# A change to a kernel

A Trainium2 kernel in raw Bass. Each change is traced through the code before it is run; then its result is given, and at the end why.

## The inputs

From the reference program:

~~~python
kernel_name = 'mk_rec_standalone_d1_rec_r8_199663'
_drawn_inputs = setup_inputs
def setup_inputs(seed: int=0):
    np.random.seed(seed)
    _w = jnp.asarray
    def _rec_inputs():
        import jax
        import jax.numpy as jnp
        _rk = jax.random.key(seed)
        r_input_data = jax.random.uniform(jax.random.fold_in(_rk, 1), (1024, 12500), jnp.float32, 0.0, 1)
        return r_input_data
    r_input_data = _rec_inputs()
    def _L0_rec_setup():
        import jax, jax.numpy as jnp
        import numpy as np
        B, N_DIMS, EMBED_DIM = (1024, 12500, 16)
        H1, H2 = (128, 64)
        def _xavier(key, shape):
            fan_in, fan_out = (shape[-1], shape[-2] if len(shape) > 1 else shape[-1])
            lim = jnp.sqrt(6.0 / (fan_in + fan_out)).astype(jnp.float32)
            return jax.random.uniform(key, shape, jnp.float32, -lim, lim)
        key = jax.random.key(seed)
        ks = jax.random.split(key, 9)
        input_data = jax.random.uniform(ks[0], (B, N_DIMS), jnp.float32)
        W_lin = _xavier(ks[1], (1, N_DIMS))
        b_lin = jnp.zeros((1,), jnp.float32)
        factors = _xavier(ks[2], (N_DIMS, EMBED_DIM))
        W1 = _xavier(ks[3], (H1, EMBED_DIM))
        b1 = jnp.zeros((H1,), jnp.float32)
        W2 = _xavier(ks[4], (H2, H1))
        b2 = jnp.zeros((H2,), jnp.float32)
        W3 = _xavier(ks[5], (1, H2))
        b3 = jnp.zeros((1,), jnp.float32)
        return {'input_data': input_data, 'W_lin': W_lin, 'b_lin': b_lin, 'factors': factors, 'W1': W1, 'b1': b1, 'W2': W2, 'b2': b2, 'W3': W3, 'b3': b3}
    _L0_rec_all = _L0_rec_setup()
    _L0_rec_in = {k: v for k, v in _L0_rec_all.items() if k in ('W_lin', 'b_lin', 'factors', 'W1', 'b1', 'W2', 'b2', 'W3', 'b3')}
    del _L0_rec_all
    return {'r_input_data': r_input_data, 'L0_rec_W_lin': _L0_rec_in['W_lin'], 'L0_rec_b_lin': _L0_rec_in['b_lin'], 'L0_rec_factors': _L0_rec_in['factors'], 'L0_rec_W1': _L0_rec_in['W1'], 'L0_rec_b1': _L0_rec_in['b1'], 'L0_rec_W2': _L0_rec_in['W2'], 'L0_rec_b2': _L0_rec_in['b2'], 'L0_rec_W3': _L0_rec_in['W3'], 'L0_rec_b3': _L0_rec_in['b3']}
def setup_inputs(seed=0):
    import zlib
    import numpy as np
    out = dict(_drawn_inputs(seed))
    spreads = {'L0_rec_b1': (0.0, 2.0), 'L0_rec_b2': (0.0, 2.0)}
    factors = {'L0_rec_W2': 4.11,
     'r_input_data': 2.809,
     'L0_rec_W_lin': 8.0,
     'L0_rec_factors': 3.77,
     'L0_rec_W1': 4.883}
    for name, (base, spread) in spreads.items():
        noise = np.random.default_rng([zlib.crc32(name.encode()), seed]).standard_normal(out[name].shape)
        drawn = base * np.exp(spread * noise) if base else spread * noise
        out[name] = jnp.asarray(drawn.astype(out[name].dtype))
    for name, factor in factors.items():
        out[name] = (out[name] * factor).astype(out[name].dtype)
    return out
~~~

## The kernel

This version passes the check below. Lines that stand in the diff are not repeated here, as marked.

~~~python
from contextlib import ExitStack
import concourse.bass as bass
from concourse import mybir
ALU = mybir.AluOpType
ACT = mybir.ActivationFunctionType
AX = mybir.AxisListType
F32 = mybir.dt.float32
BF16 = mybir.dt.bfloat16
# ... lines 9 to 44 stand in the diff
        def bank(name):
            return ctx.enter_context(nc.psum_tensor(name, [P, HALF], F32))
# ... lines 47 to 105 stand in the diff
        p_h2_done = sem("p_h2_done")
        h2a_ready = sem("h2a_ready")
        h2b_ready = sem("h2b_ready")
# ... lines 109 to 212 stand in the diff
                    nc.scalar.copy(lin[:, h, u, :], p_lin[h][:, u * QUART:(u + 1) * QUART]).then_inc(lin_ready, 1)
            def layer1(h):
                act.wait_ge(p_h1_done, 2 * h + 1)
                nc.scalar.activation(h1[:, h, 0, :], p_h1[0][:, 0:QUART], ACT.Relu,
# ... lines 217 to 389 stand in the diff
                    if h == 1:
# ... lines 391 to 396 stand in the diff
                        pe.wait_ge(h2a_ready if u == 0 else h2b_ready, 1)
                    pe.wait_ge(h1a_ready if u == 0 else h1b_ready, h + 1)
# ... lines 399 to 460 stand in the diff
    import concourse.bacc as bacc
# ... lines 462 to 485 stand in the diff
    fm_kernel(nc, *args, out)
    r = run_bass_kernel_spmd(nc, [{f"in_{name}": a for name, a in arrays.items()}], core_ids=[0])
    return r.results[0]["out_y"]
~~~

## The check

Each version is built for the chip and then run in the instruction-level simulator with its race detector on. The run must end, and the outputs must be finite and agree with the reference within bounds. A version can fail by a data race, a semaphore race, a deadlock, NaN or inf, wrong values, a read of memory that it has not written, or a refusal by the build. The simulator fills memory that was never written with NaN and refuses most reads of bytes that still belong to an earlier tile.

## Change 1, to the kernel above

~~~diff
--- before.py
+++ after.py
@@ -9,36 +9,40 @@
 B, N, EMB = 1024, 12500, 16
 H1, H2 = 128, 64
 P = 128
-CHUNKS = 2
-RING = 8
-GROUPS = (N - P) // (P * CHUNKS)
-ROUNDS = GROUPS // RING
-LAST = N - P - GROUPS * P * CHUNKS
-assert ROUNDS * RING == GROUPS and 0 < LAST <= P and RING % 4 == 0
 LIN = EMB + 1
 WC = LIN + 1
+REST = N % P
+CHUNKS = 4
+RING = 4
+SQ = 2
+GROUPS = 22
+ROUNDS = GROUPS // RING
+PART = GROUPS - ROUNDS * RING
+ENDS = (N - REST) // P - 1 - GROUPS * CHUNKS
+W_END = 1 + GROUPS * CHUNKS
+W_ALL = W_END + ENDS
+assert ENDS == 8 and RING % SQ == 0
 HALF = B // 2
 QUART = HALF // 2
 EIGHTH = QUART // 2
-SQ = 4
-END = 4
-DVE_PER_PAIR = 2 * CHUNKS - 1
+PIECES = ((0, 0, 4), (0, 4, 4), (1, 0, 4), (1, 4, 2), (1, 6, 1), (1, 7, 1))
 C_W1 = 0
 C_W2 = C_W1 + H1
 C_B1 = C_W2 + H2
 C_B2 = C_B1 + 1
 C_W3 = C_B2 + 1
-C_BLIN = C_W3 + 2
+C_BLIN = C_W3 + 1
 C_B3 = C_BLIN + 1
 C_SX = C_B3 + 1
 C_SE = C_SX + 1
-C_ONE = C_SE + 1
-C_ALL = C_ONE + 1
-def fm_kernel(nc, xT, w_all, w_last, params, out):
+C_ROW = C_SE + 1
+C_ALL = C_ROW + 4
+ADDS = CHUNKS - 1
+def fm_kernel(nc, xT, x_end, w_all, w_last, params, out):
     x_first = xT[0:P, :]
-    x_groups = xT[P:P + GROUPS * P * CHUNKS, :].rearrange("(g p c) b -> g p (c b)", p=P, c=CHUNKS)
-    x_last = xT[N - LAST:N, :]
-    out_rows = out.rearrange("(h t b) -> t h b", h=2, t=4)
+    x_rest = xT[P:P + REST, :]
+    x_groups = xT[P + REST:, :].rearrange("(g p c) b -> g p (c b)", p=P, c=CHUNKS)
+    out_rows = out.rearrange("(h t b) -> h t b", h=2, t=4)
     with ExitStack() as ctx:
         def sb(name, shape, dt=F32):
             return ctx.enter_context(nc.sbuf_tensor(name, shape, dt))
@@ -47,59 +51,59 @@
         def sem(name):
             return ctx.enter_context(nc.semaphore(name))
         xf = sb("xf", [P, B])
+        xl = sb("xl", [P, B])
         xr = sb("xr", [P, RING, CHUNKS, B])
-        xl = sb("xl", [P, B])
-        w = sb("w", [P, 1 + GROUPS * CHUNKS, WC])
-        wl = sb("wl", [P, WC])
+        xe = sb("xe", [P, 2, ENDS, HALF])
+        w = sb("w", [P, W_ALL, LIN])
+        s_all = sb("s_all", [P, W_ALL])
+        wl = sb("wl", [P, LIN])
+        sl = sb("sl", [P, 1])
         wr = sb("wr", [P, RING, CHUNKS, WC])
-        fsq = sb("fsq", [P, 1 + GROUPS * CHUNKS, EMB])
+        fsq = sb("fsq", [P, W_ALL, EMB])
         fsql = sb("fsql", [P, EMB])
         sq = sb("sq", [P, SQ, CHUNKS, B])
         sqf = sb("sqf", [P, B])
+        sql = sb("sql", [P, B])
         acc = sb("acc", [P, B])
-        prod = sb("prod", [P, B])
         pr = sb("pr", [P, C_ALL])
         bias = sb("bias", [P, 1])
         zero = sb("zero", [P, HALF], BF16)
+        ones = sb("ones", [P, 1])
         lin = sb("lin", [P, 2, 2, QUART])
-        sqs = sb("sqs", [P, 2, HALF])
         h1 = sb("h1", [P, 2, 2, QUART])
-        h2 = sb("h2", [P, 2, 2, QUART])
-        gsq = sb("gsq", [P, QUART])
-        z = sb("z", [P, QUART])
-        sg = sb("sg", [P, QUART])
-        y = sb("y", [P, QUART])
+        h2 = sb("h2", [P, 2, QUART])
+        gsq = sb("gsq", [P, 2, EIGHTH])
+        sg = sb("sg", [P, 2, EIGHTH])
+        y = sb("y", [P, 2, EIGHTH])
         warm = sb("warm", [P, 1])
         p_lin = [bank("p_lin0"), bank("p_lin1")]
-        p_sq = bank("p_sq")
+        p_tot = [bank("p_tot0"), bank("p_tot1")]
         p_h1 = [bank("p_h10"), bank("p_h11")]
         p_h2 = bank("p_h2")
-        p_tot = bank("p_tot")
         p_es = bank("p_es")
         first_landed = sem("first_landed")
+        rest_landed = sem("rest_landed")
         x_landed = [sem(f"x_landed{s}") for s in range(RING)]
-        end_landed = [[sem(f"end_landed{i}{h}") for h in range(2)] for i in range(END)]
-        last_landed = [sem("last_landed0"), sem("last_landed1")]
+        end_landed = [sem(f"end_landed{i}") for i in range(len(PIECES))]
         w_landed = sem("w_landed")
         wl_landed = sem("wl_landed")
         pr_landed = sem("pr_landed")
         y_stored = sem("y_stored")
         zero_set = sem("zero_set")
-        acc_set = sem("acc_set")
-        pads_set = sem("pads_set")
+        ones_set = sem("ones_set")
         fsq_ready = sem("fsq_ready")
         s_ready = sem("s_ready")
         bias_ready = sem("bias_ready")
         wr_ready = sem("wr_ready")
         squared = sem("squared")
-        sqf_ready = sem("sqf_ready")
+        first_squared = sem("first_squared")
         added = sem("added")
         lin_used = sem("lin_used")
         sq_used = sem("sq_used")
-        prod_ready = sem("prod_ready")
+        end_squared = sem("end_squared")
+        product_ready = sem("product_ready")
         p_lin_done = sem("p_lin_done")
         lin_ready = sem("lin_ready")
-        sqs_ready = sem("sqs_ready")
         p_h1_done = sem("p_h1_done")
         h1a_ready = sem("h1a_ready")
         h1b_ready = sem("h1b_ready")
@@ -109,104 +113,106 @@
         p_es_done = sem("p_es_done")
         gsq_ready = sem("gsq_ready")
         p_tot_done = sem("p_tot_done")
-        z_ready = sem("z_ready")
         sg_ready = sem("sg_ready")
         y_ready = sem("y_ready")
         block = ctx.enter_context(nc.Block())
         def group(r, s):
             return RING * r + s
-        def pair(r, s):
-            return (RING // 2) * r + s // 2
-        def squares_by(r, s, c):
-            return CHUNKS * group(r, s) + c + 1
-        def adds_by(r, s):
-            return 1 + DVE_PER_PAIR * pair(r, s) + (CHUNKS if s % 2 == 0 else DVE_PER_PAIR)
-        BODY = RING - END
-        SQUARES = squares_by(ROUNDS - 1, BODY - 1, CHUNKS - 1)
-        ADDS = adds_by(ROUNDS - 1, BODY - 1)
-        PAIRS = pair(ROUNDS - 1, BODY - 1) + 1
-        def unit(i, h):
-            return h * END + i
-        def adds_with(i, h):
-            return ADDS + min(unit(i, h) + 1, 2 * END - 1)
+        def adds_by(g, c):
+            return 2 + ADDS * g + c + 1
         def half(h):
             return slice(h * HALF, (h + 1) * HALF)
+        def end_sq(h, c, n):
+            return sq[:, h].rearrange("p c b -> p (c b)")[:, c * HALF:(c + n) * HALF]
+        def by_vector(n):
+            return 1 if n > 1 else 0
         @block.sync
         def _(sp):
             sp.dma_start(xf[:, :], x_first).then_inc(first_landed, 16)
+            sp.dma_start(xl[0:REST, :], x_rest).then_inc(rest_landed, 16)
             for s in range(RING):
                 sp.dma_start(xr[:, s].rearrange("p c b -> p (c b)"), x_groups[s]).then_inc(x_landed[s], 16)
-            def free(r, s):
+            def load(r, s):
                 sp.wait_ge(lin_used, group(r - 1, s) + 1)
-                sp.wait_ge(squared, squares_by(r - 1, s, CHUNKS - 1))
-            def load(r, s):
-                free(r, s)
+                sp.wait_ge(squared, 2 * group(r - 1, s) + 2)
                 sp.dma_start(xr[:, s].rearrange("p c b -> p (c b)"),
                              x_groups[bass.ds(group(r, s), 1)].rearrange("g p n -> (g p) n")
                              ).then_inc(x_landed[s], 16)
-            with sp.Fori(1, ROUNDS - 1) as r:
+            with sp.Fori(1, ROUNDS) as r:
                 for s in range(RING):
                     load(r, s)
-            for s in range(BODY):
-                load(ROUNDS - 1, s)
+            for s in range(PART):
+                load(ROUNDS, s)
+            at = 0
+            for i, (h, c, n) in enumerate(PIECES):
+                rows = x_end[at:at + P * n * HALF].rearrange("(p m) -> p m", p=P)
+                sp.dma_start(xe[:, h, c:c + n, :].rearrange("p c b -> p (c b)"), rows).then_inc(end_landed[i], 16)
+                at += P * n * HALF
             for h in range(2):
-                for i in range(END):
-                    if h == 0:
-                        free(ROUNDS - 1, BODY + i)
-                    x_chunks = x_groups[GROUPS - END + i].rearrange("p (c b) -> p c b", c=CHUNKS)
-                    sp.dma_start(xr[:, BODY + i, :, half(h)], x_chunks[:, :, half(h)]).then_inc(end_landed[i][h], 16)
-                sp.dma_start(xl[0:LAST, half(h)], x_last[:, half(h)]).then_inc(last_landed[h], 16)
-            sp.wait_ge(y_ready, 1)
-            sp.dma_start(out_rows, y[0:P:32, :].rearrange("t (h b) -> t h b", h=2)).then_inc(y_stored, 16)
-            sp.wait_ge(y_stored, 16)
+                sp.wait_ge(y_ready, h + 1)
+                sp.dma_start(out_rows[h], y[0:P:32, h, :]).then_inc(y_stored, 16)
+            sp.wait_ge(y_stored, 32)
         @block.gpsimd
         def _(pool):
             def place(r, s):
-                nc.gpsimd.tensor_copy(
-                    wr[:, s].rearrange("p c k -> p (c k)"),
-                    w[:, bass.ds(1 + CHUNKS * group(r, s), CHUNKS), :].rearrange("p c k -> p (c k)")
-                ).then_inc(wr_ready, 1)
-            pool.wait_ge(s_ready, 1)
+                at = 1 + CHUNKS * group(r, s)
+                nc.gpsimd.tensor_copy(wr[:, s, :, 0:LIN], w[:, bass.ds(at, CHUNKS), :]).then_inc(wr_ready, 1)
+                if type(r) is int and group(r, s) == 0:
+                    pool.wait_ge(s_ready, 1)
+                else:
+                    if type(r) is not int or r > 0:
+                        pool.wait_ge(sq_used, group(r - 1, s) + 1)
+                        pool.wait_ge(added, adds_by(group(r - 1, s), ADDS - 1))
+                nc.gpsimd.tensor_copy(wr[:, s, :, LIN:WC].rearrange("p c k -> p (c k)"),
+                                      s_all[:, bass.ds(at, CHUNKS)]).then_inc(wr_ready, 1)
+            pool.wait_ge(w_landed, 16)
             for s in range(RING):
                 place(0, s)
+            def replace(r, s):
+                pool.wait_ge(lin_used, group(r - 1, s) + 1)
+                place(r, s)
             with pool.Fori(1, ROUNDS) as r:
                 for s in range(RING):
-                    pool.wait_ge(lin_used, group(r - 1, s) + 1)
-                    if s % 2 == 1:
-                        pool.wait_ge(sq_used, pair(r - 1, s) + 1)
-                    pool.wait_ge(added, adds_by(r - 1, s))
-                    place(r, s)
+                    replace(r, s)
+            for s in range(PART):
+                replace(ROUNDS, s)
         @block.scalar
         def _(act):
             act.dma_start(w[:, :, :].rearrange("p c k -> p (c k)"), w_all).then_inc(w_landed, 16)
-            act.dma_start(wl[0:LAST, :], w_last).then_inc(wl_landed, 16)
+            act.dma_start(wl[0:REST, :], w_last).then_inc(wl_landed, 16)
             act.dma_start(pr[:, :], params).then_inc(pr_landed, 16)
             act.wait_ge(zero_set, 1)
             nc.scalar.activation(warm[:, :], zero[:, 0:1], ACT.Sigmoid)
             act.wait_ge(first_landed, 16)
-            nc.scalar.activation(sqf[:, :], xf[:, :], ACT.Square).then_inc(sqf_ready, 1)
+            nc.scalar.activation(sqf[:, :], xf[:, :], ACT.Square).then_inc(first_squared, 1)
+            act.wait_ge(rest_landed, 16)
+            nc.scalar.activation(sql[0:REST, :], xl[0:REST, :], ACT.Square).then_inc(first_squared, 1)
             def square(r, s):
+                g = group(r, s)
                 act.wait_ge(x_landed[s], 16 * (r + 1))
-                if type(r) is not int or group(r, s) >= SQ:
-                    act.wait_ge(added, adds_by(r, s - SQ))
-                    if s % 2 == 1:
-                        act.wait_ge(sq_used, pair(r, s - SQ) + 1)
-                for c in range(CHUNKS):
-                    nc.scalar.activation(sq[:, s % SQ, c, :], xr[:, s, c, :], ACT.Square).then_inc(squared, 1)
+                if type(r) is not int or g >= SQ:
+                    act.wait_ge(added, adds_by(g - SQ, ADDS - 1))
+                    act.wait_ge(sq_used, g - SQ + 1)
+                for c in range(0, CHUNKS, 2):
+                    nc.scalar.activation(sq[:, s % SQ, c:c + 2, :], xr[:, s, c:c + 2, :],
+                                         ACT.Square).then_inc(squared, 1)
             for s in range(RING):
                 square(0, s)
-            with act.Fori(1, ROUNDS - 1) as r:
+            with act.Fori(1, ROUNDS) as r:
                 for s in range(RING):
                     square(r, s)
-            for s in range(BODY):
-                square(ROUNDS - 1, s)
-            def square_half(i, h):
-                s = BODY + i
-                act.wait_ge(end_landed[i][h], 16)
-                if h == 0:
-                    act.wait_ge(added, adds_by(ROUNDS - 1, s - SQ))
-                    act.wait_ge(sq_used, pair(ROUNDS - 1, s - SQ) + s % 2)
-                nc.scalar.activation(sq[:, s % SQ, :, half(h)], xr[:, s, :, half(h)], ACT.Square).then_inc(squared, 1)
+            for s in range(PART):
+                square(ROUNDS, s)
+            def square_end(i):
+                h, c, n = PIECES[i]
+                n -= by_vector(n)
+                act.wait_ge(end_landed[i], 16)
+                if c == 0:
+                    g = GROUPS - SQ + h
+                    act.wait_ge(added, adds_by(g, ADDS - 1))
+                    act.wait_ge(sq_used, g + 1)
+                nc.scalar.activation(end_sq(h, c, n), xe[:, h, c:c + n, :].rearrange("p c b -> p (c b)"),
+                                     ACT.Square).then_inc(end_squared, 1)
             def copy_lin(h):
                 act.wait_ge(p_lin_done, h + 1)
                 for u in range(2):
@@ -217,173 +223,167 @@
                                      bias=pr[:, C_B1:C_B1 + 1]).then_inc(h1a_ready, 1)
             def layer2(h):
                 act.wait_ge(p_h2_done, 2 * h + 1)
-                nc.scalar.activation(h2[0:H2, h, 0, :], p_h2[0:H2, 0:QUART], ACT.Relu,
+                nc.scalar.activation(h2[0:H2, h, :], p_h2[0:H2, 0:QUART], ACT.Relu,
                                      bias=pr[0:H2, C_B2:C_B2 + 1]).then_inc(h2a_ready, 1)
-            for i in range(END):
-                square_half(i, 0)
+            def embedding_square(h):
+                act.wait_ge(p_es_done, h + 1)
+                nc.scalar.activation(gsq[:, h, :], p_es[:, 0:EIGHTH], ACT.Square).then_inc(gsq_ready, 1)
+            def sigmoid(h):
+                act.wait_ge(p_tot_done, h + 1)
+                nc.scalar.activation(sg[:, h, :], p_tot[h][:, 0:EIGHTH], ACT.Sigmoid,
+                                     bias=bias[:, :]).then_inc(sg_ready, 1)
+            square_end(0)
+            square_end(1)
             copy_lin(0)
             act.wait_ge(pr_landed, 16)
-            square_half(0, 1)
+            square_end(2)
             layer1(0)
-            square_half(1, 1)
-            square_half(2, 1)
-            act.wait_ge(pads_set, 1)
+            embedding_square(0)
+            square_end(3)
             layer2(0)
-            square_half(3, 1)
+            square_end(4)
+            act.wait_ge(bias_ready, 1)
+            sigmoid(0)
             copy_lin(1)
             layer1(1)
-            act.wait_ge(p_es_done, 1)
-            nc.scalar.activation(gsq[:, :], p_es[:, 0:QUART], ACT.Square).then_inc(gsq_ready, 1)
+            embedding_square(1)
             layer2(1)
-            act.wait_ge(bias_ready, 1)
-            act.wait_ge(z_ready, 1)
-            nc.scalar.activation(sg[:, :], z[:, :], ACT.Sigmoid, bias=bias[:, :]).then_inc(sg_ready, 1)
+            sigmoid(1)
         @block.vector
         def _(dve):
             nc.vector.memset(zero[:, :], 0.0).then_inc(zero_set, 1)
-            nc.vector.memset(acc[:, :], 0.0).then_inc(acc_set, 1)
-            nc.vector.memset(h2[:, :, :, :], 0.0).then_inc(pads_set, 1)
-            nc.vector.memset(sqs[:, :, :], 0.0).then_inc(pads_set, 1)
+            nc.vector.memset(ones[:, :], 1.0).then_inc(ones_set, 1)
             dve.wait_ge(w_landed, 16)
             nc.vector.scalar_tensor_tensor(fsq[:, :, :], w[:, :, 0:EMB], -0.5, w[:, :, 0:EMB],
                                            ALU.mult, ALU.mult).then_inc(fsq_ready, 1)
             dve.wait_ge(wl_landed, 16)
-            nc.vector.scalar_tensor_tensor(fsql[0:LAST, :], wl[0:LAST, 0:EMB], -0.5, wl[0:LAST, 0:EMB],
+            nc.vector.scalar_tensor_tensor(fsql[0:REST, :], wl[0:REST, 0:EMB], -0.5, wl[0:REST, 0:EMB],
                                            ALU.mult, ALU.mult).then_inc(fsq_ready, 1)
             dve.wait_ge(fsq_ready, 1)
-            nc.vector.tensor_reduce(w[:, :, LIN:WC], fsq[:, :, :], AX.X, ALU.add).then_inc(s_ready, 1)
+            nc.vector.tensor_reduce(s_all[:, :], fsq[:, :, :], AX.X, ALU.add).then_inc(s_ready, 1)
             dve.wait_ge(fsq_ready, 2)
-            nc.vector.tensor_reduce(wl[0:LAST, LIN:WC], fsql[0:LAST, :], AX.X, ALU.add).then_inc(s_ready, 1)
+            nc.vector.tensor_reduce(sl[0:REST, :], fsql[0:REST, :], AX.X, ALU.add).then_inc(s_ready, 1)
             dve.wait_ge(pr_landed, 16)
             nc.vector.tensor_tensor(bias[:, :], pr[:, C_BLIN:C_BLIN + 1], pr[:, C_B3:C_B3 + 1],
                                     ALU.add).then_inc(bias_ready, 1)
-            dve.wait_ge(acc_set, 1)
-            dve.wait_ge(s_ready, 1)
-            dve.wait_ge(sqf_ready, 1)
-            nc.vector.scalar_tensor_tensor(acc[:, :], sqf[:, :], w[:, 0, LIN:WC], acc[:, :],
+            dve.wait_ge(s_ready, 2)
+            dve.wait_ge(first_squared, 1)
+            nc.vector.tensor_scalar(acc[:, :], sqf[:, :], s_all[:, 0:1], None, ALU.mult).then_inc(added, 1)
+            dve.wait_ge(first_squared, 2)
+            dve.wait_ge(added, 1)
+            nc.vector.scalar_tensor_tensor(acc[0:REST, :], sql[0:REST, :], sl[0:REST, :], acc[0:REST, :],
                                            ALU.mult, ALU.add).then_inc(added, 1)
             def add(r, s):
-                dve.wait_ge(wr_ready, group(r, s) + 1)
-                chunks = CHUNKS if s % 2 == 0 else CHUNKS - 1
-                for c in range(chunks):
-                    dve.wait_ge(squared, squares_by(r, s, c))
-                    dve.wait_ge(added, adds_by(r, s) - chunks + c)
+                g = group(r, s)
+                dve.wait_ge(wr_ready, 2 * g + 2)
+                for c in range(ADDS):
+                    dve.wait_ge(squared, 2 * g + c // 2 + 1)
+                    dve.wait_ge(added, adds_by(g, c) - 1)
                     nc.vector.scalar_tensor_tensor(acc[:, :], sq[:, s % SQ, c, :], wr[:, s, c, LIN:WC],
                                                    acc[:, :], ALU.mult, ALU.add).then_inc(added, 1)
             for s in range(RING):
                 add(0, s)
-            with dve.Fori(1, ROUNDS - 1) as r:
+            with dve.Fori(1, ROUNDS) as r:
                 for s in range(RING):
                     add(r, s)
-            for s in range(BODY):
-                add(ROUNDS - 1, s)
-            def add_half(i, h):
-                if unit(i, h) == 2 * END - 1:
-                    return
-                s = BODY + i
-                dve.wait_ge(wr_ready, GROUPS - END + i + 1)
-                dve.wait_ge(squared, SQUARES + unit(i, h) + 1)
-                dve.wait_ge(added, adds_with(i, h) - 1)
-                nc.vector.scalar_tensor_tensor(acc[:, half(h)], sq[:, s % SQ, 0, half(h)], wr[:, s, 0, LIN:WC],
-                                               acc[:, half(h)], ALU.mult, ALU.add).then_inc(added, 1)
-            def product(h):
-                dve.wait_ge(last_landed[h], 16)
-                nc.vector.scalar_tensor_tensor(prod[0:LAST, half(h)], xl[0:LAST, half(h)], wl[0:LAST, LIN:WC],
-                                               xl[0:LAST, half(h)], ALU.mult, ALU.mult).then_inc(prod_ready, 1)
+            for s in range(PART):
+                add(ROUNDS, s)
+            def product(i):
+                h, c, n = PIECES[i]
+                c += n - 1
+                dve.wait_ge(end_landed[i], 16)
+                if i < 2:
+                    dve.wait_ge(sq_used, GROUPS - SQ + h + 1)
+                nc.vector.scalar_tensor_tensor(end_sq(h, c, 1), xe[:, h, c, :], s_all[:, W_END + c:W_END + c + 1],
+                                               xe[:, h, c, :], ALU.mult, ALU.mult).then_inc(product_ready, 1)
             def layer1(h):
                 dve.wait_ge(p_h1_done, 2 * h + 2)
                 nc.vector.tensor_scalar(h1[:, h, 1, :], p_h1[1][:, 0:QUART], pr[:, C_B1:C_B1 + 1], 0.0,
                                         ALU.add, ALU.max).then_inc(h1b_ready, 1)
             def layer2(h):
                 dve.wait_ge(p_h2_done, 2 * h + 2)
-                nc.vector.tensor_scalar(h2[H2:P, h, 1, :], p_h2[H2:P, 0:QUART], pr[H2:P, C_B2:C_B2 + 1], 0.0,
+                nc.vector.tensor_scalar(h2[H2:P, h, :], p_h2[H2:P, 0:QUART], pr[H2:P, C_B2:C_B2 + 1], 0.0,
                                         ALU.add, ALU.max).then_inc(h2b_ready, 1)
-            add_half(0, 0)
-            dve.wait_ge(pads_set, 2)
-            dve.wait_ge(sq_used, PAIRS)
-            for h in range(2):
-                rows = slice(h * P // 2, (h + 1) * P // 2)
-                nc.vector.tensor_copy(sqs[rows, h, :], p_sq[rows, :]).then_inc(sqs_ready, 1)
-            for i in range(1, END):
-                add_half(i, 0)
-            dve.wait_ge(s_ready, 2)
+            def scale(h):
+                dve.wait_ge(sg_ready, h + 1)
+                nc.vector.tensor_scalar(y[:, h, :], sg[:, h, :], 5.0, 0.5, ALU.mult, ALU.add).then_inc(y_ready, 1)
             product(0)
+            product(1)
+            dve.wait_ge(sq_used, GROUPS)
+            product(2)
             layer1(0)
-            add_half(0, 1)
-            add_half(1, 1)
+            product(3)
             layer2(0)
-            for i in range(2, END):
-                add_half(i, 1)
-            product(1)
+            product(5)
+            scale(0)
             layer1(1)
             layer2(1)
-            dve.wait_ge(gsq_ready, 1)
-            dve.wait_ge(p_tot_done, 1)
-            nc.vector.scalar_tensor_tensor(z[:, :], gsq[:, :], 0.5, p_tot[:, 0:QUART],
-                                           ALU.mult, ALU.add).then_inc(z_ready, 1)
-            dve.wait_ge(sg_ready, 1)
-            nc.vector.tensor_scalar(y[:, :], sg[:, :], 5.0, 0.5, ALU.mult, ALU.add).then_inc(y_ready, 1)
+            scale(1)
         @block.tensor
         def _(pe):
             def add_mm(out, lhsT, rhs):
                 return nc.tensor.matmul(out, lhsT, rhs, start=False, stop=False, skip_group_check=True)
-            def tile_rows(ps, tile, rows, width=HALF):
-                return ps[32 * tile:32 * tile + rows, 0:width]
+            def rows(ps, lhsT, rhs):
+                for t in range(4):
+                    mm = add_mm(ps[32 * t:32 * t + 1, 0:EIGHTH], lhsT, rhs(t))
+                return mm
+            def eighth(a, t):
+                return a[:, t * EIGHTH:(t + 1) * EIGHTH]
             pe.wait_ge(zero_set, 1)
-            for ps in (*p_lin, p_sq, p_tot, p_es):
+            for ps in (*p_lin, *p_tot, p_es):
                 nc.tensor.matmul(ps[:, :], zero[:, 0:P], zero[:, :], start=True, stop=False, skip_group_check=True)
             pe.wait_ge(first_landed, 16)
             pe.wait_ge(w_landed, 16)
             for h in range(2):
-                add_mm(tile_rows(p_lin[h], 2 * h, LIN), w[:, 0, 0:LIN], xf[:, half(h)])
-            def squares_of_pair(r, s):
-                pe.wait_ge(squared, squares_by(r, s, CHUNKS - 1))
-                c, s = CHUNKS - 1, s % RING
+                add_mm(p_lin[h][0:LIN, :], w[:, 0, :], xf[:, half(h)])
+            pe.wait_ge(rest_landed, 16)
+            pe.wait_ge(wl_landed, 16)
+            for h in range(2):
+                add_mm(p_lin[h][32:32 + LIN, :], wl[0:REST, :], xl[0:REST, half(h)])
+            def squares_before(r, s):
+                g = group(r, s) - 1
+                pe.wait_ge(squared, 2 * g + 2)
+                s = (s - 1) % RING
                 for h in range(2):
-                    mm = add_mm(tile_rows(p_sq, 2 * h + s // 2 % 2, 1), wr[:, s, c, LIN:WC],
-                                sq[:, s % SQ, c, half(h)])
+                    mm = rows(p_tot[h], wr[:, s, ADDS, LIN:WC], lambda t: eighth(sq[:, s % SQ, ADDS, half(h)], t))
                 mm.then_inc(sq_used, 1)
             def multiply(r, s):
                 pe.wait_ge(x_landed[s], 16 * (r + 1))
-                pe.wait_ge(wr_ready, group(r, s) + 1)
-                for c in range(CHUNKS):
-                    for h in range(2):
-                        mm = add_mm(tile_rows(p_lin[h], 2 * h + c, LIN), wr[:, s, c, 0:LIN], xr[:, s, c, half(h)])
+                pe.wait_ge(wr_ready, 2 * group(r, s) + 1)
+                for h in range(2):
+                    for c in range(CHUNKS):
+                        mm = add_mm(p_lin[h][32 * c:32 * c + LIN, :], wr[:, s, c, 0:LIN], xr[:, s, c, half(h)])
                 mm.then_inc(lin_used, 1)
-                if s % 2 == 0 and not (type(r) is int and group(r, s) == 0):
-                    squares_of_pair(r, s - 1)
+                if not (type(r) is int and group(r, s) == 0):
+                    squares_before(r, s)
             for s in range(RING):
                 multiply(0, s)
-            with pe.Fori(1, ROUNDS - 1) as r:
+            with pe.Fori(1, ROUNDS) as r:
                 for s in range(RING):
                     multiply(r, s)
-            for s in range(BODY):
-                multiply(ROUNDS - 1, s)
-            def col(i):
-                return pr[:, i:i + 1]
-            def multiply_half(i, h):
-                s = BODY + i
-                pe.wait_ge(end_landed[i][h], 16)
-                pe.wait_ge(wr_ready, GROUPS - END + i + 1)
-                for c in range(CHUNKS):
-                    for u in range(2):
-                        t, q = 2 * c + u, slice(u * QUART, (u + 1) * QUART)
-                        add_mm(p_lin[h][32 * t:32 * t + LIN, q], wr[:, s, c, 0:LIN],
-                               xr[:, s, c, h * HALF + u * QUART:h * HALF + (u + 1) * QUART])
-            def multiply_last(h):
-                pe.wait_ge(last_landed[h], 16)
-                for t in range(4):
-                    mm = add_mm(p_lin[h][32 * t:32 * t + LIN, t * EIGHTH:(t + 1) * EIGHTH], wl[0:LAST, 0:LIN],
-                                xl[0:LAST, h * HALF + t * EIGHTH:h * HALF + (t + 1) * EIGHTH])
-                mm.then_inc(p_lin_done, 1)
-            def rows(ps, h, lhsT, rhs):
-                for t in range(4):
-                    mm = add_mm(ps[32 * t:32 * t + 1, h * EIGHTH:(h + 1) * EIGHTH], lhsT(t), rhs(t))
-                return mm
-            def eighth(a, t):
-                return a[:, t * EIGHTH:(t + 1) * EIGHTH]
-            def lin_eighth(h, t):
-                return eighth(lin[:, h].rearrange("p u b -> p (u b)"), t)
+            for s in range(PART):
+                multiply(ROUNDS, s)
+            def multiply_end(i):
+                h, c0, n = PIECES[i]
+                pe.wait_ge(end_landed[i], 16)
+                parts = 4 // n
+                width = HALF // parts
+                for c in range(n):
+                    for u in range(parts):
+                        t = c * parts + u
+                        mm = add_mm(p_lin[h][32 * t:32 * t + LIN, u * width:(u + 1) * width],
+                                    w[:, W_END + c0 + c, :], xe[:, h, c0 + c, u * width:(u + 1) * width])
+                if c0 + n == ENDS:
+                    mm.then_inc(p_lin_done, 1)
+            def squares_end(i):
+                h, c0, n = PIECES[i]
+                pe.wait_ge(end_squared, i + 1)
+                for c in range(c0, c0 + n - by_vector(n)):
+                    rows(p_tot[h], s_all[:, W_END + c:W_END + c + 1], lambda t: eighth(end_sq(h, c, 1), t))
+            def products_end(i, k):
+                h, c0, n = PIECES[i]
+                pe.wait_ge(product_ready, k)
+                rows(p_tot[h], ones[:, :], lambda t: eighth(end_sq(h, c0 + n - 1, 1), t))
             def layer1(h):
                 for u in range(2):
                     pe.wait_ge(lin_ready, 2 * h + u + 1)
@@ -391,6 +391,24 @@
                         pe.wait_ge(h1a_ready if u == 0 else h1b_ready, 1)
                     nc.tensor.matmul(p_h1[u][:, 0:QUART], pr[:, C_W1:C_W1 + H1], lin[:, h, u, :],
                                      start=True, stop=True).then_inc(p_h1_done, 1)
+            def lin_rows(h, t):
+                return eighth(lin[:, h].rearrange("p u b -> p (u b)"), t)
+            def embedding_sum(h):
+                if h == 1:
+                    pe.wait_ge(gsq_ready, 1)
+                for t in range(4):
+                    mm = nc.tensor.matmul(p_es[32 * t:32 * t + 1, 0:EIGHTH], pr[:, C_SE:C_SE + 1], lin_rows(h, t),
+                                          start=True, stop=True, skip_group_check=True)
+                mm.then_inc(p_es_done, 1)
+            def linear_term(h):
+                rows(p_tot[h], pr[:, C_SX:C_SX + 1], lambda t: lin_rows(h, t))
+            def added_squares(h):
+                pe.wait_ge(added, adds_by(GROUPS - 1, ADDS - 1))
+                rows(p_tot[h], ones[:, :], lambda t: eighth(acc[:, half(h)], t))
+            def embedding_square(h):
+                pe.wait_ge(gsq_ready, h + 1)
+                for t in range(4):
+                    add_mm(p_tot[h][32 * t:32 * t + 1, 0:EIGHTH], pr[:, C_ROW + t:C_ROW + t + 1], gsq[:, h, :])
             def layer2(h):
                 for u in range(2):
                     if h == 1:
@@ -399,62 +417,46 @@
                     nc.tensor.matmul(p_h2[u * H2:(u + 1) * H2, 0:QUART], pr[:, C_W2:C_W2 + H2], h1[:, h, u, :],
                                      start=True, stop=True).then_inc(p_h2_done, 1)
             def layer3(h):
-                pe.wait_ge(h2a_ready, h + 1)
-                pe.wait_ge(h2b_ready, h + 1)
-                return rows(p_tot, h, lambda t: col(C_W3 + t // 2),
-                            lambda t: h2[:, h, t // 2, t % 2 * EIGHTH:(t % 2 + 1) * EIGHTH])
-            def embedding_sum(h):
-                return rows(p_es, h, lambda t: col(C_SE), lambda t: lin_eighth(h, t))
-            def linear_term(h):
-                rows(p_tot, h, lambda t: col(C_SX), lambda t: lin_eighth(h, t))
-            def own_squares(h):
-                rows(p_tot, h, lambda t: col(C_ONE), lambda t: eighth(sqs[:, h], t))
-            def added_squares(h):
-                pe.wait_ge(added, adds_with(END - 1, h))
-                rows(p_tot, h, lambda t: col(C_ONE), lambda t: eighth(acc[:, half(h)], t))
-            def last_squares(h):
-                pe.wait_ge(prod_ready, h + 1)
-                rows(p_tot, h, lambda t: pr[0:LAST, C_ONE:C_ONE + 1], lambda t: eighth(prod[0:LAST, half(h)], t))
-            def squares_of_half(i, h, c):
-                pe.wait_ge(squared, SQUARES + unit(i, h) + 1)
-                s = BODY + i
-                rows(p_tot, h, lambda t: wr[:, s, c, LIN:WC], lambda t: eighth(sq[:, s % SQ, c, half(h)], t))
-            multiply_half(0, 0)
-            squares_of_pair(ROUNDS - 1, BODY - 1)
-            for i in range(1, END):
-                multiply_half(i, 0)
-                squares_of_half(i - 1, 0, 1)
+                for t in range(4):
+                    u = t // 2
+                    pe.wait_ge(h2a_ready if u == 0 else h2b_ready, h + 1)
+                    mm = add_mm(p_tot[h][32 * t:32 * t + 1, 0:EIGHTH], pr[u * H2:(u + 1) * H2, C_W3:C_W3 + 1],
+                                h2[u * H2:(u + 1) * H2, h, t % 2 * EIGHTH:(t % 2 + 1) * EIGHTH])
+                mm.then_inc(p_tot_done, 1)
+            multiply_end(0)
+            squares_before(ROUNDS, PART)
+            pe.wait_ge(s_ready, 2)
+            pe.wait_ge(ones_set, 1)
+            multiply_end(1)
+            squares_end(0)
+            products_end(0, 1)
             pe.wait_ge(pr_landed, 16)
-            pe.wait_ge(sqs_ready, 2)
-            own_squares(0)
-            own_squares(1)
-            pe.wait_ge(wl_landed, 16)
-            multiply_last(0)
-            squares_of_half(END - 1, 0, 1)
-            multiply_half(0, 1)
             layer1(0)
             embedding_sum(0)
             linear_term(0)
-            multiply_half(1, 1)
-            squares_of_half(0, 1, 1)
+            multiply_end(2)
+            squares_end(1)
+            products_end(1, 2)
             added_squares(0)
-            last_squares(0)
+            added_squares(1)
             layer2(0)
-            multiply_half(2, 1)
-            squares_of_half(1, 1, 1)
+            embedding_square(0)
+            multiply_end(3)
+            squares_end(2)
+            products_end(2, 3)
+            multiply_end(4)
             layer3(0)
-            multiply_half(3, 1)
-            multiply_last(1)
-            squares_of_half(2, 1, 1)
-            added_squares(1)
+            multiply_end(5)
+            squares_end(3)
+            products_end(3, 4)
             layer1(1)
-            embedding_sum(1).then_inc(p_es_done, 1)
+            embedding_sum(1)
             linear_term(1)
+            squares_end(4)
+            products_end(5, 5)
             layer2(1)
-            squares_of_half(3, 1, 0)
-            squares_of_half(3, 1, 1)
-            last_squares(1)
-            layer3(1).then_inc(p_tot_done, 1)
+            embedding_square(1)
+            layer3(1)
 def kernel(r_input_data, L0_rec_W_lin, L0_rec_b_lin, L0_rec_factors, L0_rec_W1, L0_rec_b1, L0_rec_W2, L0_rec_b2,
            L0_rec_W3, L0_rec_b3):
     import numpy as np
@@ -462,24 +464,29 @@
     from concourse.bass_utils import run_bass_kernel_spmd
     f32 = np.float32
     xT = np.ascontiguousarray(np.asarray(r_input_data).T)
-    wrow = np.concatenate([np.asarray(L0_rec_factors), np.asarray(L0_rec_W_lin).T, np.zeros((N, 1), f32)], axis=1)
-    w_groups = wrow[P:N - LAST].reshape(GROUPS, P, CHUNKS * WC).transpose(1, 0, 2).reshape(P, -1)
-    w_all = np.ascontiguousarray(np.concatenate([wrow[:P], w_groups], axis=1))
-    w_last = np.ascontiguousarray(wrow[N - LAST:])
+    main = N - ENDS * P
+    ends = xT[main:].reshape(ENDS, P, 2, HALF)
+    x_end = np.concatenate([ends[c:c + n, :, h].transpose(1, 0, 2).ravel() for h, c, n in PIECES])
+    xT = np.ascontiguousarray(xT[:main])
+    wrow = np.concatenate([np.asarray(L0_rec_factors), np.asarray(L0_rec_W_lin).T], axis=1)
+    w_groups = wrow[P + REST:main].reshape(GROUPS, P, CHUNKS * LIN).transpose(1, 0, 2).reshape(P, -1)
+    w_ends = wrow[main:].reshape(ENDS, P, LIN).transpose(1, 0, 2).reshape(P, -1)
+    w_all = np.ascontiguousarray(np.concatenate([wrow[:P], w_groups, w_ends], axis=1))
+    w_last = np.ascontiguousarray(wrow[P:P + REST])
     params = np.zeros((P, C_ALL), f32)
     for t in range(4):
         params[32 * t:32 * t + EMB, C_W1:C_W1 + H1] = np.asarray(L0_rec_W1).T
         params[32 * t:32 * t + EMB, C_SE] = 1.0
         params[32 * t + EMB, C_SX] = 1.0
+        params[32 * t, C_ROW + t] = 0.5
     params[:, C_W2:C_W2 + H2] = np.asarray(L0_rec_W2).T
     params[:, C_B1] = np.asarray(L0_rec_b1)
     for h in range(2):
         params[h * H2:(h + 1) * H2, C_B2] = np.asarray(L0_rec_b2)
-        params[h * H2:(h + 1) * H2, C_W3 + h] = np.asarray(L0_rec_W3)[0]
+        params[h * H2:(h + 1) * H2, C_W3] = np.asarray(L0_rec_W3)[0]
     params[:, C_BLIN] = np.asarray(L0_rec_b_lin)
     params[:, C_B3] = np.asarray(L0_rec_b3)
-    params[:, C_ONE] = 1.0
-    arrays = {"xT": xT, "w_all": w_all, "w_last": w_last, "params": params}
+    arrays = {"xT": xT, "x_end": x_end, "w_all": w_all, "w_last": w_last, "params": params}
     nc = bacc.Bacc("TRN2", target_bir_lowering=False, num_devices=1)
     args = [nc.dram_tensor(f"in_{name}", a.shape, F32, kind="ExternalInput").ap() for name, a in arrays.items()]
     out = nc.dram_tensor("out_y", (B,), F32, kind="ExternalOutput").ap()
~~~

### Trace

1. Hunks in order.
- Constants: `CHUNKS = 4`, `RING = 4`, `SQ = 2`, `GROUPS = 22`, new `PIECES` and `C_ROW`.
- Buffers: new `xe`, `s_all`, `sl`, `sql`, `ones`. `h2`, `gsq`, `sg`, `y` change shape. `sqs`, `prod`, `z` go, and `p_tot` becomes two banks in place of `p_sq`.
- Semaphores: `rest_landed`, flat `end_landed`, `ones_set`, `first_squared`, `end_squared`, `product_ready`.
- Sync: rest load, ring loads, six end pieces, two stores.
- Pool: `place` becomes two copies, two `wr_ready` counts per group.
- Scalar: two squares per group, then end squares and per-half tails.
- Vector: three adds per group, then `product`, layers, `scale`.
- Tensor: `squares_before` one group late, `multiply_end`, new tail.
- Host: layouts for `x_end`, `w_all`, `params`.

2. Constants. 12500 = 97·128 + 84, so `REST` = 84 and `ENDS` = 97 − 1 − 88 = 8. `ROUNDS` = 5, `PART` = 2, `W_END` = 89, `W_ALL` = 97. `xT[P + REST:]` has 88·128 rows after the host cut, which is 22 groups of 512. The assert holds.

3. Space. `xr` 65536, `xe` and `sq` 32768 each, seven to eight 4 KiB buffers, `w` 6596, `fsq` 6208 and small ones come to about 181 KB per partition, well below 208 KiB. PSUM: two each of `p_lin`, `p_tot`, `p_h1`, plus `p_h2` and `p_es`, exactly 8 banks.

4. Host layouts. A piece is `ends[c:c + n, :, h].transpose(1, 0, 2)`, so (p, n, HALF), matching the sync view "(p m) -> p m". `w_groups` keeps (g p c) order like `x_groups`. `w_ends` gives column `W_END + c` the rows of end chunk c. Output row 32t of half h goes to `out_rows[h]`, row t, which is batch h·512 + t·128. These agree.

5. Is the `xr` ring safe? `load(1, 0)` waits `lin_used` ≥ 1 and `squared` ≥ 2; Tensor and Scalar are the only readers. At r = 3, s = 2 it waits 11 and 22, and `load(5, 1)` waits 18 and 36. Each equals the completion of the slot's previous group.

6. Is the `sq` ring safe? `square` for g = 2 waits `added` ≥ 5 and `sq_used` ≥ 1. Adds of group 0 give 3, 4, 5, since two initial accumulations give 2. `squares_before` at multiply 1 supplies `sq_used` 1. At g = 21 the waits are 62 and 20, both met by group 19. No circularity: squares of g − 2 are consumed at multiply g − 1, which does not need square g. Adds with c = 0, 1 wait 2g + 1, and c = 2 waits 2g + 2, matching the two-chunk activations.

7. `wr` reuse. The first copy of g waits `lin_used` ≥ g − 3, and the second waits `sq_used` ≥ g − 3 plus `added` for group g − 4. Columns 0:17 are read only by `multiply`; column 17 by adds and `squares_before`. Overwrites are therefore ordered. The first-round copy of `s_all` waits `s_ready`.

8. Does each reader of `wr` wait for its writer? Increments: first copy of g makes `wr_ready` 2g + 1, second makes 2g + 2. `multiply` waits 2g + 1 and reads only `0:LIN`: sufficient. `add` waits 2g + 2: sufficient. `squares_before(r, s)` reads `wr[:, s, ADDS, LIN:WC]` of group g − 1, which needs 2(g − 1) + 2 = 2g, but its only wait is `pe.wait_ge(squared, 2 * g + 2)`. Inside `multiply`, the preceding wait of 2g + 1 covers it: g = 1 has waited 3 for a needed 2; g = 12 has waited 25 for 24; g = 21 has waited 43 for 42.

9. The last call stands outside `multiply`: `multiply_end(0)` then `squares_before(ROUNDS, PART)`. Its group is 5·4 + 2 − 1 = 21, slot 1. It needs `wr_ready` 44, yet Tensor's largest wait so far is 43. `multiply_end(0)` reads `w` and waits only `end_landed[0]`.

10. Is 44 implied by another chain? `squared` ≥ 44 comes from Scalar, whose waits before it are `x_landed[1]`, `added` ≥ 62 and `sq_used` ≥ 20. `added` 62 is Vector's last add of group 19, which waited `wr_ready` ≥ 40. `end_landed[0]` follows Sync, which waited `lin_used` 18 and `squared` 36. `p_*` counters are not yet involved. Vector's add of group 21 does wait 44, but Tensor meets `added` only later, in `added_squares(0)`. The second copy's semaphore count, 44, is therefore not acquired before the read. The first copy's 43 says nothing of the later instruction on Pool.

11. So Pool's write of `wr[:, 1, :, 17]` for group 21 and Tensor's read of `wr[:, 1, 3, 17]` are unordered. In time the copy may usually finish early, since it waits only for group 17's `sq_used` 18 and adds; values would then be right. Without an edge the pair is still a race.

12. End squares. `end_sq` gives slot h eight 512-wide chunks. `square_end(0)` waits `added` for group 20 and `sq_used` 21; `square_end(2)` waits group 21 and 22. Vector's products 0 and 1 wait 21, the others 22. Scalar and Vector write different chunks: pieces 0–3 leave the last one to Vector, piece 4 is Scalar's, piece 5 Vector's. Five `end_squared` and five `product_ready` counts match the largest waits, 5 and 5.

13. Tail ordering. `p_lin_done` rises for pieces 1 and 5 only. `layer1(0)` follows `copy_lin(0)`; Scalar's `layer1(0)` follows `square_end(2)`, whose `sq_used` wait Tensor has already met. `layer3(0)` waits `h2a_ready` and `h2b_ready`; every half-0 contribution to `p_tot[0]` is issued before it, and `sigmoid(0)` reads that bank while later writes go to `p_tot[1]`. `embedding_sum(1)` waits `gsq_ready` 1 before reusing `p_es`. No cycle appears.

14. Operand legality and initialisation. `p_tot`, `p_lin` and `p_es` are zeroed over all 128 rows, so whole-bank reads are finite. `layer3` uses rows 64–127 for both operands when u = 1, with outputs in quadrants 2 and 3; the two row tiles write different quadrants, whereas the Trainium skill on PSUM reports its measured row-tile collision for one bank × quadrant. `h2` is read only on the written halves. The rearrange of `wr[:, s, :, LIN:WC]` merges a unit dimension; no printed line refuses it.

15. Weighing: arithmetic, counts and layouts agree. The one fault is the missing edge from Pool's second copy of group 21 to the last `squares_before`. It is independent of values, and a detector following semaphore counts should report it. What remains uncertain is whether an early copy hides it. The forecast is a data race on `wr`.

Verdict before the run: it fails with a data race (chance of passing: 22 in 100).

### Result

The version failed with a data race.

~~~text
RaceCondition: Single-core race (core 0)
READ(wr) without proper synchronization with prior op WRITE(wr) which is Pool instruction #48, but this READ is only synchronized with Pool instructions through #47.
Prior Instruction I-294 :  PL TensorCopy wait:S[added]>=56 out=[dt.float32@wr_set+89:[[288, 128], [18, 4]]] in=[dt.float32@s_all_set+85:[[97, 128], [1, 4]]]  update:S[wr_ready]++1
Current Instruction I-893 :  PE Matmult wait:S[squared]>=44 out=[dt.float32@p_tot0_set:[[512, 1], [1, 128]]] in=[dt.float32@sq_set+7168:[[8192, 128], [1, 128]], dt.float32@wr_set+143:[[288, 128], [1, 1]]] start_tensor_calc=False stop_tensor_calc=False tile_size=(128, 32) tile_position=(0, 0) 
~~~

## Trying a fix

Steps 8 to 11 found this. Pool #48 is I-294, whose `wr_ready` increment makes 44. I-893, waiting `squared` 44, is the final `squares_before(ROUNDS, PART)`, covered only through #47. It needs 44 itself; the calls inside `multiply` already have their count.

~~~diff
--- before.py
+++ after.py
@@ -425,4 +425,5 @@
                 mm.then_inc(p_tot_done, 1)
             multiply_end(0)
+            pe.wait_ge(wr_ready, 2 * GROUPS)
             squares_before(ROUNDS, PART)
             pe.wait_ge(s_ready, 2)
~~~

22 groups make two Pool counts each, so 44 is reached and names the second copy of group 21. That copy waits only for `added` 56, `sq_used` 18 and earlier Pool work, none of which needs the final call, so no cycle forms. No space or value changes. The main remaining risk is a tail fault hidden by the early stop, such as Vector's `product(3)` reusing bytes its last add read. Chance of passing: 86 in 100.

The patched version passed the check.

The pass confirms that the added wait closes the reported race and that the tail, run to its end, shows no fault that the early stop had hidden; it was not run on a chip. The patch cures the fault and adds only the missing order. It gives up the final `squares_before` running ahead of group 21's second copy, an overlap that was never safe. A wait for `wr_ready` at 2 * g + 2 inside `squares_before` would give the same order; the calls inside `multiply` already have that count.

## Why change 1 failed

The rule: a read must be synchronized with the other engine's write of the same bytes, and a lower count of a semaphore does not cover a later instruction. It is in the message itself. Earlier, one Pool copy filled all columns of a slot, so the `wr_ready` wait that Tensor made before multiplying a group covered its later read of column `LIN` too.

A chip can be harmed: the engines are independent, as the Trainium skill's architecture page says, and a late Pool copy leaves group 17's `s_all` values in column `LIN` of the slot.

The trace in hindsight. The forecast of a data race on `wr` was right. Steps 8 to 10 decided it and hold: step 8 covers the calls inside `multiply`, step 9 finds the one call outside it, and step 10 rules out the chain through `squared`.

Step 15's doubt whether an early copy hides the race is settled: the detector objects. The patched version's pass answers, for the simulator, step 14's open point on the merged view and step 13's tail ordering; it settles nothing about row tiles on a chip.

To carry over. When one copy is split into two with separate counts, recheck each delayed reader of the second part, above all the call after the loop that no following iteration's wait covers.
